# A change to a kernel

A Trainium2 kernel in raw Bass. Each change is traced through the code before it is run; then its result is given, and at the end why.

## The inputs

The reference program's inputs, by name, type and shape:

~~~text
x: float32 [4096, 128]
adj: float32 [4096, 4096]
L0_gnn_kernel: float32 [128, 128]
L0_gnn_bias: float32 [128]
L0_gnn_beta: float32 [4096]
L1_gnn_H_v: float32 [128, 1]
L2_gnn_W: float32 [128, 256]
L2_gnn_b: float32 [128]
L3_gnn_Wq: float32 [128, 128]
L3_gnn_bq: float32 [128]
L3_gnn_Wk: float32 [128, 128]
L3_gnn_bk: float32 [128]
L3_gnn_Wv: float32 [128, 128]
L3_gnn_bv: float32 [128]
L3_gnn_Ws: float32 [128, 128]
L3_gnn_bs: float32 [128]
L3_gnn_Wb: float32 [384, 1]
~~~

## The kernel

This version passes the check below. Parts that the changes do not touch are left out, as marked.

~~~python
from contextlib import ExitStack
import numpy as np
import concourse.bass as bass
from concourse import mybir
F32 = mybir.dt.float32
BF16 = mybir.dt.bfloat16
F16 = mybir.dt.float16
I32 = mybir.dt.int32
ALU = mybir.AluOpType
ACT = mybir.ActivationFunctionType
AX = mybir.AxisListType
P = 128
# ... lines 13 to 20 left out
H = 4
C = P // H
NC = N // P
QC = 4
QW = QC * P
HALF = QC // 2
NP = N // QW
QUADS = T * NP
NBUF = 6
# ... lines 30 to 40 left out
FT = 8
# ... lines 42 to 47 left out
SCALE = float(np.float32(1.0) / np.float32(np.sqrt(C)))
def build(nc, x, adj_rows, k0, b0, beta, hv, w2, b2, wq, bq, wkvs, bkvs, wb, out, h1_table, h2_table, kv_table,
          adj_table, mask_table):
    ctx = ExitStack()
    with ctx:
# ... lines 53 to 85 left out
        work = sb("work", [P, 30592])
# ... lines 87 to 100 left out
        stage = sb("stage", [P, NBUF, QC], I32)
        adj_stage = sb("adj_stage", [P, 2, QC], I32)
        node_flat = sb("node_flat", [P, FLAT * QC], I32)
# ... lines 104 to 128 left out
        adj_flat = sb("adj_flat", [P, FLAT * QC], I32)
        pairs = sb("pairs", [P, 2 * NB + 1], I32)
        last_pair = sb("last_pair", [P, 1], I32)
        ring = work[:, 0:4 * 4096].rearrange("p (q m n) -> p q m n", q=NQ, m=MQ)
        selfterm = work[:, 16384:20480].rearrange("p (t f) -> p t f", t=T)
        degp = work[:, 20480:22528].rearrange("p (q n) -> p q n", q=NQ)
        half_sum = work[:, 16384:18432].rearrange("p (m n) -> p m n", m=MQ // 2)
        quarter_sum = work[:, 18432:19456].rearrange("p (m n) -> p m n", m=MQ // 4)
        hbeta = work[:, 19456:19968].rearrange("p (t f) -> p t f", t=TB)
        upd = work[:, 22528:23040].rearrange("p (t f) -> p t f", t=TB)
        inv = work[:, 23040:23044]
        ag = work[:, 29568:30592].rearrange("p (h c n) -> p h c n", h=4, c=HALF)
        onehot = work[:, 23048:27144].bitcast(F16).rearrange("p (b s m) -> p b s m", b=2, s=P)
        coded = work[:, 27144:29192].bitcast(F16).rearrange("p (b v c m) -> p b v c m", b=2, v=2, c=NC)
        quarters = work[:, 29192:29448].rearrange("p (b s) -> p b s", b=2)
        ac = work[:, 0:3072].rearrange("p (b c n) -> p b c n", b=NBUF, c=QC)
        hg1 = work[:, 3072:6168].rearrange("p (b c f) -> p b c f", b=NBUF, c=QC)
        hg2 = work[:, 2048:4096].rearrange("p (b c f) -> p b c f", b=NBUF2, c=QC)
        kvg = work[:, 0:6144].rearrange("p (b c f) -> p b c f", b=NBUF, c=QC)
        neg = work[:, 6168:6680]
# ... lines 149 to 155 stand in the diff
        outT, hmean = (work[:, 15360 + P * n:15360 + P * n + P] for n in range(2))
        sm = work[:, 15616:16384]
        qs = work[:, 16384:17152].rearrange("p (b n) -> p b n", b=NBUF)
        mk = work[:, 17152:18688].bitcast(BF16).rearrange("p (b n) -> p b n", b=NBUF)
        junks = work[:, 24704:24960].rearrange("p (n f) -> p n f", n=2)
        junk = junks[:, 0, :]
        kvrow = work[:, 6656:7680].rearrange("p (b f) -> p b f", b=TB)
        acc = work[:, 25344:29568].rearrange("p (t f) -> p t f", t=T + 1)
        acc3 = work[:, 25344:29700].rearrange("p (t h c) -> p t h c", t=T + 1, h=H)
        fin = work[:, 8704:12800].rearrange("p (v t f) -> p v t f", v=4, t=FT)
        qT = work[:, 20480:24704]
        xr = h_sb
        rden3 = work[:, 29700:29700 + H * T].rearrange("p (t h) -> p t h", h=H)
        zed3 = work[:, 29956:29956 + T]
        xz = h_wide[:, :, P:P + 1]
        prodw = work[:, 6656:7680].rearrange("p (t f) -> p t f", t=FT)
        ps = ctx.enter_context(nc.psum_tensor("ps", [P, 8, 512], F32))
        ld = sem("ld")
# ... lines 174 to 212 left out
        e_ready = {k: sem(f"e_ready{k}") for k in (1, 3)}
        al_ready = {k: sem(f"al_ready{k}") for k in (1, 3)}
        eT_done = {k: sem(f"eT_done{k}") for k in (1, 3)}
        eT_out = {k: sem(f"eT_out{k}") for k in (1, 3)}
        eT_outd = sem("eT_outd")
        pv_done = {k: sem(f"pv_done{k}") for k in (1, 2, 3)}
        pv_read = {k: sem(f"pv_read{k}") for k in (1, 2, 3)}
        stat_done2 = sem("stat_done2")
        cap_ready = sem("cap_ready")
# ... lines 222 to 226 left out
        kT_out = sem("kT_out")
        s_done = sem("s_done")
        s_read = sem("s_read")
# ... lines 230 to 244 left out
        var_ready = sem("var_ready")
        std_ready = sem("std_ready")
        ht_ready = [sem(f"ht_ready{k}") for k in range(4)]
        tr_done, hT_ready, proj_done = sem("tr_done"), sem("hT_ready"), sem("proj_done")
        post_done = {k: sem(f"post_done{k}") for k in (1, 2, 3)}
        x_full = [sem(f"x_full{i}") for i in range(2)]
        hbeta_ready = sem("hbeta_ready")
        link_sum = sem("link_sum")
        slot_full = [sem(f"slot_full{q}") for q in range(NQ)]
        slot_used = [sem(f"slot_used{q}") for q in range(NQ)]
        slot_summed = [sem(f"slot_summed{q}") for q in range(NQ)]
        agg_done = sem("agg_done")
        agg_out = sem("agg_out")
        up_done = sem("up_done")
        up_used = sem("up_used")
        deg_done = sem("deg_done")
        primed = [flag_ready, flag_ready, slot_seen, agg_out, up_used, up_done, deg_done, place_read,
                  list_read, list_read, list_done, list_done, kT_done, kT_out, s_done, s_read,
                  oT_out, o_done, lgT_ready, lg_done, cap_ready, eT_outd, mk_ready, mk_ready] + [mk_free] * NBUF
        for k in (1, 2, 3):
            primed += [pv_done[k], pv_done[k], pv_read[k], pv_read[k], state_reset[k]]
        for k in (1, 3):
            primed += [mx_ready[k], e_ready[k], e_ready[k], al_ready[k], eT_done[k], eT_out[k]]
        link_ln = sem("link_ln")
        link_up = sem("link_up")
        link_m = sem("link_m")
        link_u = sem("link_u")
        link_w = sem("link_w")
        xs_ready = sem("xs_ready")
        NLD = 15
        def wait(eng, s, value):
            if isinstance(value, int) and value <= 0:
                return
            eng.wait_ge(s, value)
        def settle(eng):
            eng.nop(nofuse=True)
        def each_tile(eng, body, n=T):
            for b in range(TB):
                body(b, b)
            with eng.Fori(1, n // TB) as i:
                for b in range(TB):
                    body(TB * i + b, b)
# ... lines 287 to 300 left out
        def rows_stored(eng, k, t, b):
            wait(eng, row_stored[b], 4 * T * (k - 1) + 4 * (t - b))
        def wide_row(v):
            return v.rearrange("p (a f) -> p a f", a=1).to_broadcast([P, FT, P])
        class Quad:
            def __init__(self, turn, b, bufs=NBUF):
                self.turn, self.b, self.q, self.bufs = turn + b // bufs, b % bufs, bufs * turn + b, bufs
            def ahead(self, n):
                turn = self.turn + (self.b + n) // self.bufs if (self.b + n) // self.bufs else self.turn
                return Quad(turn, (self.b + n) % self.bufs, self.bufs)
        def turns_of(eng):
            return eng.value_load(stepsi[0:1, 0:1], min_val=1, max_val=STEPS)
        def each_quad(eng, body, last=None):
            last = turns_of(eng) if last is None else last
            with eng.Fori(0, last) as i:
                for b in range(NBUF):
                    body(Quad(i, b))
            return last
        def sparse_quads(eng, body, beside=None, between=None):
            for turn in range(FIXED):
                for b in range(NBUF2):
                    body(Quad(turn, b, NBUF2))
# ... lines 323 to 327 left out
            with eng.Fori(FIXED, last) as i:
                for b in range(NBUF2):
                    body(Quad(i, b, NBUF2))
            return last
        def first_sparse(eng):
            return eng.value_load(bounds[0:1, DT:DT + 1], min_val=DT, max_val=DT * NP)
        def quad_of_unit(u):
            return -(-(u + 1 - EARLY) // EACH) - 1
        BUFS = {1: NBUF, 2: NBUF2, 3: NBUF}
        def loads_of_layer_1(g, turns):
            return turns + (1 if g.b < NBUF - 1 else 0)
        def adj_loaded(eng, k, g, turns=None):
            parts = {1: 2, 2: 1, 3: 3}[k]
            copied = 16 if k != 2 and g.b < NBUF - 1 else 0
            done = 32 * loads_of_layer_1(g, turns) - copied if k == 3 else 0
            eng.wait_ge(ac_full[k][g.b], 16 * parts * (g.turn + 1) - copied + done)
        def nodes_gathered(eng, k, g, turns=None):
            done = 16 * QC * loads_of_layer_1(g, turns) if k == 3 else 0
# ... lines 346 to 351 stand in the diff
            def __init__(self, dve, s, per, turn=0):
                self.dve, self.s, self.per, self.base, self.n = dve, s, per, per * turn, 0
            def __call__(self, ins):
                self.n += 1
                assert self.n <= self.per
                ins.then_inc(self.s, 1)
                self.dve.wait_ge(self.s, self.base + self.n)
                settle(self.dve)
            def end(self):
                assert self.n == self.per, self.n
        def adj_block(nb, q):
            return adj_rows[bass.ds(nb * (P * T * TB), P * T * TB), :].rearrange(
                "(p m t) n -> p m (t n)", p=P, m=T)[:, q * MQ:(q + 1) * MQ, :]
        @block.sync
        def _(sp):
            block_rows = adj_block
            for i in range(2):
                tiles = slice(T // 2 * i, T // 2 * (i + 1))
# ... lines 370 to 409 left out
            def adj_read(eng, k, q):
                if k == 3:
                    eng.wait_ge(s_read, H * q + 1)
                else:
                    s, n = {1: (lgT_ready, 1), 2: (pv_done[2], 2)}[k]
                    eng.wait_ge(s, q + n)
            def load_adj(k):
                begin = first_sparse(sp) if k == 2 else 0
                bufs = BUFS[k]
                def load_index(g):
                    sp.dma_start(stage[:, g.b, :], node_flat[:, bass.ds(QC * g.q, QC)]).then_inc(ac_full[k][g.b], 16)
                def load(g):
                    q, b = g.q + begin, g.b
                    if k == 3:
                        t = quad_value(sp, quad_tile, q, T)
                        sp.dma_start(mk[:, b, :], mask_table[bass.ds(q * P, P), :]).then_inc(ac_full[k][b], 16)
                        sp.dma_start(qs[:, b, :], qT[:, bass.ds(t * P, P)]).then_inc(ac_full[k][b], 16)
                        return
                    sp.dma_start(ac[:, b, :, :], adj_table[bass.ds(q * P + P, P), :]
                                 .rearrange("p (c n) -> p c n", c=QC)).then_inc(ac_full[k][b], 16)
                def store_mask(g):
                    sp.wait_ge(mk_ready, g.q + 3)
                    settle(sp)
                    sp.dma_start(mask_table[bass.ds(g.q * P, P), :], mk[:, g.b, :]).then_inc(mk_stored[g.b], 16)
# ... lines 434 to 437 left out
                def step(g):
                    adj_read(sp, k, g.q)
                    if k != 2:
                        load_index(g.ahead(bufs - 1))
                    load(g.ahead(bufs - 1))
# ... lines 443 to 445 left out
                for b in range(bufs - 1):
                    load(Quad(0, b, bufs))
                steps = sparse_quads(sp, step) if k == 2 else each_quad(sp, step)
                if k == 1:
                    end = Quad(steps, 0)
                    sp.wait_ge(mk_ready, end.q + 3)
                    for n in range(NBUF - 1):
                        sp.dma_start(mask_table[bass.ds((end.q + n) * P, P), :], mk[:, 0, :]).then_inc(mk_all, 16)
                    sp.wait_ge(mk_all, 16 * (NBUF - 1))
                    settle(sp)
                for b in range(bufs - 1):
                    adj_loaded(sp, k, Quad(steps, b, bufs), steps)
                    settle(sp)
                return steps
            with sp.Fori(0, 2 * NB) as n:
# ... lines 461 to 463 left out
                end = sp.value_load(pairs[0:1, bass.ds(n + 1, 1)], min_val=1, max_val=QUADS // 2)
                with sp.Fori(first, end) as i:
# ... lines 466 to 478 left out
            for b in range(NBUF - 1):
                nodes_gathered(sp, 1, Quad(turns1, b))
# ... lines 481 to 494 left out
        def _(pool):
            for s in primed:
# ... lines 497 to 528 left out
            def place_quad(i, n):
# ... lines 530 to 532 left out
                nc.gpsimd.tensor_copy(adj_stage[:, n, :], adj_flat[:, bass.ds(2 * QC * i + QC * n, QC)]).then_inc(adj_staged, 1)
# ... lines 534 to 548 left out
            with pool.Fori(0, 2 * NB) as n:
# ... lines 550 to 552 left out
                end = pool.value_load(pairs[0:1, bass.ds(n + 1, 1)], min_val=1, max_val=QUADS // 2)
                with pool.Fori(first, end) as i:
# ... lines 555 to 559 left out
            def gather_nodes(k):
                rows, table = {1: (hg1, h1_table), 2: (hg2, h2_table), 3: (kvg, kv_table)}[k]
# ... lines 562 to 564 left out
                def place_index(g):
                    nc.gpsimd.tensor_copy(stage[:, g.b, :], node_flat[:, bass.ds(QC * (g.q + begin), QC)]).then_inc(first_staged, 1)
                def gather(g):
                    b = g.b
                    if isinstance(g.q, int) and g.q < firsts[k]:
# ... lines 570 to 572 left out
                    else:
                        adj_loaded(pool, k, g, turns)
                    settle(pool)
                    for c in range(QC):
# ... lines 577 to 579 left out
                def step(g):
                    pool.wait_ge(pv_done[k], g.q + 2)
                    gather(g.ahead(bufs - 1))
                for b in range(firsts[k]):
                    place_index(Quad(0, b, bufs))
# ... lines 585 to 588 left out
                for b in range(bufs - 1):
                    gather(Quad(0, b, bufs))
                steps = sparse_quads(pool, step) if k == 2 else each_quad(pool, step, turns)
                for b in range(bufs - 1):
                    nodes_gathered(pool, k, Quad(steps, b, bufs), turns)
# ... lines 594 to 604 left out
        def _(act):
            def normalise(k):
# ... lines 607 to 609 left out
                def relu(t, b):
                    if k in (2, 3):
                        wait(act, tr_done, T * (k - 2) + t - 3)
                    if k == 1:
                        wait(act, mean_done, t - 3)
                        rows_stored(act, k, t, b)
                    to = h_sb[:, t, :] if k == 0 else h_t[:, b, 0:P]
                    nc.scalar.activation(to, x_sb[:, t, :], ACT.Relu, bias=nmean[:, bass.ds(t, 1)],
                                         scale=rstd[:, bass.ds(t, 1)]).then_inc(ht_ready[k], 1)
                def features(t, b):
                    act.wait_ge(tr_done, T * (k - 2) + t + 1)
                    wait(act, proj_done, T * (k - 2) + t - 1)
                    nc.scalar.activation(hT[:, b % 2, :], ps[:, b % 2, 0:P], ACT.Copy).then_inc(hT_ready, 1)
                    if k == 3 and not (isinstance(t, int) and t == 0):
                        queries(t - 1, (b - 1) % TB)
                def queries(t, b):
                    act.wait_ge(proj_done, T * (k - 2) + t + 1)
                    nc.scalar.activation(qT[:, bass.ds(t * P, P)], ps[:, 4 + b % 2, 0:P], ACT.Identity,
                                         bias=bq_sb[:, 0:1]).then_inc(q_out, 1)
# ... lines 629 to 644 left out
            def use_exp():
                nc.scalar.activation(tiny[:, 0:1], ones[:, 0:1], ACT.Exp)
# ... lines 647 to 655 left out
            def see(nb, b, first=False, final=False):
# ... lines 657 to 660 left out
                for t in range(TB):
                    ins = nc.scalar.activation(hbeta[:, t, :], h_sb[:, nb * TB + t, :], ACT.Copy,
                                               scale=beta_sb[:, bass.ds(nb * TB + t, 1)])
# ... lines 664 to 687 left out
            for n in range(BEHIND):
                act.dma_start(adj_table[bass.ds(last * (2 * P) + (n + 1) * P, P), :].rearrange("p (c n) -> p c n", c=QC),
                              zeros[:, :].rearrange("p (a n) -> p a n", a=1).to_broadcast([P, QC, P])).then_inc(adj_pads, 16)
            grown, nbest, alpha, part = (sm[:, 3 + NBUF * n:3 + NBUF * n + NBUF] for n in range(1, 5))
            def exps1(g):
                q, b = g.q, g.b
                act.wait_ge(mx_ready[1], q + 2)
                act.wait_ge(eT_done[1], q + 1)
                act.wait_ge(pv_read[1], q + 1)
                nc.scalar.activation(alpha[:, b:b + 1], grown[:, b:b + 1], ACT.Exp).then_inc(al_ready[1], 1)
                nc.scalar.activation(e1[:, b % 2, :], ps[:, b % 2, :], ACT.Exp, bias=nbest[:, b:b + 1],
                                     accum_out=part[:, b:b + 1]).then_inc(e_ready[1], 1)
            def mask1(g):
                act.wait_ge(mk_free, g.q + 1)
                nc.scalar.activation(mk[:, g.b, :], ps[:, g.b % 2, :], ACT.Relu, bias=half_neg[:, 0:1],
                                     scale=-1.0).then_inc(mk_ready, 1)
            def turned1(g):
                act.wait_ge(eT_done[1], g.q + 2)
                act.wait_ge(pv_done[1], g.q + 2)
                nc.scalar.activation(eT[:, :, 0, :], ps[:, 3, :].rearrange("p (c n) -> p c n", c=QC),
                                     ACT.Copy).then_inc(eT_out[1], 1)
            def step1(g):
                turned1(g)
                exps1(g.ahead(1))
                mask1(g.ahead(1))
            use_exp()
            act.wait_ge(tables_ready, 1)
            exps1(Quad(0, 0))
            mask1(Quad(0, 0))
            each_quad(act, step1)
            normalise(2)
            act.wait_ge(slot_full[1], 16 * (NB + 1))
            settle(act)
            for s in range(2, DB * NQ):
                nb, q = s // NQ, s % NQ
                if nb:
                    act.wait_ge(slot_used[q] if q < NQ - 1 else agg_done, NB + nb)
                    settle(act)
                act.dma_start(ring2[:, q, :, :], adj_block(nb, q)).then_inc(slot_full[q], 16)
                if nb and q == NQ - 1:
                    dense_out(nb - 1)
            dense_out(DB - 1)
            normalise(3)
            def keys(g):
                q, b = g.q, g.b
                act.wait_ge(kT_done, q + 2)
                act.wait_ge(s_done, H * q + 1)
                nc.scalar.activation(kT[:, :], ps[:, 0, :], ACT.Copy).then_inc(kT_out, 1)
            grown3, nbest3, alpha3, part3 = (sm[:, NBUF * H * (n + 1):NBUF * H * (n + 2)].rearrange("p (b h) -> p b h", b=NBUF)
                                             for n in range(1, 5))
            def rescale(g):
                act.wait_ge(mx_ready[3], g.q + 2)
                wait(act, pv_read[3], g.q)
                nc.scalar.activation(alpha3[:, g.b, :], grown3[:, g.b, :], ACT.Exp, scale=SCALE).then_inc(al_ready[3], 1)
# ... lines 742 to 776 stand in the diff
                act.wait_ge(z_ready, i + 1)
                nc.scalar.activation(zeds, zeds, ACT.Exp).then_inc(ez_ready, 1)
            def scale(i):
                act.wait_ge(gate_ready, i + 1)
                for j in range(FT):
                    ins = nc.scalar.activation(fin[:, i, j, :], fin[:, i, j, :], ACT.Copy,
                                               scale=zed3[:, FT * i + j:FT * i + j + 1])
                ins.then_inc(scaled, 1)
            for i in range(GROUPS):
                exps_of(i)
                if i < GROUPS - 1:
                    scale(i)
        @block.vector
        def _(dve):
            def row_stats(k, nb):
                for j in range(TB):
                    ins = nc.vector.bn_stats(stats[:, TB * nb + j, :], x_sb[:, TB * nb + j, :])
                ins.then_inc(stat_done[k], 1)
            def moments(k, count):
# ... lines 796 to 811 left out
                link.end()
                nc.vector.tensor_copy(lnw[:, 0, :], nmean[:, :]).then_inc(ln_ready, 1)
            def node_terms(k):
                def score(t, b):
                    dve.wait_ge(ht_ready[1], t + 1)
                    wait(dve, post_done[1], t)
                    nc.vector.tensor_tensor_reduce(out=junk, in0=h_t[:, b, 0:P], in1=hv_bc[:, :], scale=1.0,
# ... lines 819 to 841 left out
            def place(nb):
# ... lines 843 to 869 left out
                link.end()
# ... lines 871 to 884 left out
            def lists(nb, j):
# ... lines 886 to 888 left out
                place = bass.ds(QC * begin, NC)
# ... lines 890 to 898 left out
                link.end()
            def number_quads():
# ... lines 901 to 925 left out
                link.end()
                nc.vector.tensor_copy(stepsi[:, :], steps[:, :]).then_inc(tables_ready, 1)
                dve.wait_ge(tables_ready, 1)
            def reduce_slot(nb, q):
                dve.wait_ge(slot_full[q], 16 * nb + 16 if not isinstance(nb, int) else 16 * (nb + 1))
# ... lines 931 to 933 left out
                link.end()
# ... lines 935 to 938 left out
            def update(nb):
# ... lines 940 to 953 left out
                link.end()
# ... lines 955 to 998 left out
            link.end()
# ... lines 1000 to 1011 left out
            link.end()
# ... lines 1013 to 1033 left out
            def logits(g):
                q, b = g.q, g.b
                adj_loaded(dve, 1, g)
                nodes_gathered(dve, 1, g)
                dve.wait_ge(lgT_ready, q + 1)
                wait(dve, lg_done, q)
# ... lines 1040 to 1042 left out
                link.end()
                for c in range(QC):
# ... lines 1045 to 1047 left out
            def maxima(g):
# ... lines 1049 to 1055 left out
                link.end()
                nc.vector.scalar_tensor_tensor(grown[:, b:b + 1], old, capped, best[:, b:b + 1], ALU.min, ALU.subtract)
                nc.vector.tensor_scalar(nbest[:, b:b + 1], best[:, b:b + 1], -1.0, None, ALU.mult).then_inc(mx_ready[1], 1)
            def add_up(g):
# ... lines 1060 to 1063 left out
                dve.wait_ge(e_ready[1], q + 3)
                settle(dve)
                nc.vector.scalar_tensor_tensor(total, total, alpha[:, b:b + 1], part[:, b:b + 1], ALU.mult, ALU.add)
                dve.wait_ge(pv_done[1], q + 3)
                settle(dve)
                nc.vector.scalar_tensor_tensor(acc[:, t, :], acc[:, t, :], alpha[:, b:b + 1], ps[:, 4 + b % 4, 0:P], ALU.mult,
                                               ALU.add).then_inc(pv_read[1], 1)
                dve.wait_ge(pv_read[1], q + 3)
                settle(dve)
            def finish1():
# ... lines 1074 to 1085 left out
                link.end()
            def step1(g):
                maxima(g.ahead(1))
                logits(g.ahead(2))
# ... lines 1090 to 1098 left out
            logits(Quad(0, 0))
            maxima(Quad(0, 0))
            logits(Quad(0, 1))
            end = Quad(each_quad(dve, step1), 0)
            dve.wait_ge(e_ready[1], end.q + 3)
# ... lines 1104 to 1108 left out
            def step2(g):
                q, b = g.q, g.b
                t = quad_value(dve, quad_tile, q + begin2, T)
                ahead = g.ahead(NBUF2)
                nodes_gathered(dve, 2, g)
                settle(dve)
                nc.vector.tensor_copy(stage[:, b, :], node_flat[:, bass.ds(QC * (ahead.q + begin2), QC)]).then_inc(staged2, 1)
                dve.wait_ge(pv_done[2], q + 3)
                settle(dve)
                nc.vector.tensor_tensor(acc[:, t, :], acc[:, t, :], ps[:, b, 0:P], ALU.add).then_inc(pv_read[2], 1)
                dve.wait_ge(pv_read[2], q + 3)
# ... lines 1120 to 1123 left out
            link.end()
            for n, rows in enumerate((wkvs_sb, bkvs_bc)):
                ins = nc.vector.tensor_tensor_reduce(out=junks[:, n, :], in0=rows[:, 2 * P:3 * P], in1=wb_bc[:, P:2 * P], scale=1.0,
# ... lines 1127 to 1138 left out
            def dense_added(j):
                for nb in range(DB - 1):
                    if j == quad_of_unit(T * nb + T - 1) + 2:
                        add_block(nb)
            sparse_quads(dve, step2, dense_added, lambda: add_block(DB - 1))
            dve.wait_ge(dense_read, DB)
            with dve.Fori(0, T // FT) as i:
                link = Link(dve, link_e[2], 1, i)
                tiles = bass.ds(FT * i, FT)
                xs = x_sb[:, tiles, :]
                link(nc.vector.scalar_tensor_tensor(xs, acc[:, tiles, :], 0.0, xs, ALU.max, ALU.add))
                link.end()
                for j in range(FT):
                    ins = nc.vector.bn_stats(stats[:, FT * i + j, :], x_sb[:, FT * i + j, :])
                ins.then_inc(stat_done2, 1)
            dve.wait_ge(stat_done2, T // FT + 1)
            moments(3, None)
            node_terms(3)
# ... lines 1157 to 1172 stand in the diff
                q, b = g.q, g.b
                dve.wait_ge(s_read, H * q + H + 1)
                settle(dve)
                nc.vector.tensor_tensor(grown3[:, b, :], capped3[:, b, :], best3[:, b, :], ALU.subtract)
                nc.vector.tensor_scalar(nbest3[:, b, :], best3[:, b, :], -SCALE, None, ALU.mult).then_inc(mx_ready[3], 1)
# ... lines 1178 to 1186 stand in the diff
                heads = acc3[:, bass.ds(t, 1), :, :].rearrange("p t h c -> p (t h) c")
                total = heads[:, :, C:C + 1].rearrange("p h a -> p (h a)")
                link = Link(dve, link_u, 1, q)
                dve.wait_ge(al_ready[3], q + 2)
                dve.wait_ge(e_ready[3], H * q + H + 2)
                settle(dve)
                link(nc.vector.tensor_tensor(heads, heads, per_head(alpha3[:, b, :], C + 1), ALU.mult))
                link.end()
                nc.vector.tensor_tensor(total, total, part3[:, b, :], ALU.add)
                dve.wait_ge(o_done, q + 2)
                settle(dve)
                nc.vector.tensor_tensor(heads[:, :, 0:C], heads[:, :, 0:C], ps[:, 7, P:2 * P].rearrange("p (h c) -> p h c", h=H),
                                        ALU.add).then_inc(pv_read[3], 1)
                dve.wait_ge(pv_read[3], q + 3)
                settle(dve)
            def finish3():
                link = Link(dve, link_e[3], FIN_LINKS)
                def out_of(i):
                    return fin[:, i, :, :]
                def zeds(i):
                    return zed3[:, FT * i:FT * i + FT]
                def outputs(i):
                    tiles = slice(FT * i, FT * i + FT)
                    sums = zeds(i).rearrange("p (t a) -> p t a", a=1)
                    link(nc.vector.tensor_tensor(out_of(i).rearrange("p t (c h) -> p t h c", h=H),
                                                 acc3[:, tiles, :, 0:C],
                                                 rden3[:, tiles, :].rearrange("p t (h a) -> p t h a", a=1)
                                                 .to_broadcast([P, FT, H, C]), ALU.mult))
                    link(nc.vector.tensor_tensor(prodw, out_of(i), wide_row(wb_bc[:, 0:P]), ALU.mult))
                    if i:
                        gate_of(i - 1)
                    link(nc.vector.tensor_reduce(zeds(i), prodw, AX.X, ALU.add))
                    nc.vector.tensor_tensor(sums, sums, xz[:, tiles, :], ALU.add).then_inc(z_ready, 1)
                    nc.vector.tensor_tensor(out_of(i), out_of(i), xr[:, tiles, :], ALU.subtract)
                def gate_of(i):
# ... lines 1222 to 1224 left out
                def blend(i):
                    tiles = slice(FT * i, FT * i + FT)
                    dve.wait_ge(scaled, i + 1)
                    nc.vector.tensor_tensor(x_sb[:, tiles, :], out_of(i), x_sb[:, tiles, :], ALU.add).then_inc(fin_ready, 1)
                def blend_tiles(i):
                    dve.wait_ge(gate_ready, i + 1)
                    for j in range(FT):
                        t = FT * i + j
                        ins = nc.vector.scalar_tensor_tensor(x_sb[:, t, :], fin[:, i, j, :], zed3[:, t:t + 1], x_sb[:, t, :],
                                                             ALU.mult, ALU.add)
                    ins.then_inc(fin_ready, 1)
                link(nc.vector.reciprocal(rden3, acc3[:, 0:T, :, C:C + 1].rearrange("p t h a -> p t (h a)")))
                dve.wait_ge(xs_ready, GROUPS)
                outputs(0)
                for i in range(1, GROUPS):
                    outputs(i)
                    blend(i - 1)
                gate_of(GROUPS - 1)
# ... lines 1243 to 1253 stand in the diff
            dve.wait_ge(state_reset[3], 3)
            nc.vector.tensor_scalar(capped3[:, 0, :], best3[:, NBUF - 1, :], cap[:, 0:1], None, ALU.min).then_inc(cap_ready, 1)
            nc.vector.memset(qT[:, T * P:(T + 1) * P], 0.0).then_inc(post_done[3], 1)
            dve.wait_ge(post_done[3], T)
            for i in range(GROUPS):
                tiles = slice(FT * i, FT * i + FT)
# ... lines 1260 to 1270 stand in the diff
        def _(pe):
            mm = nc.tensor.matmul
            pe.wait_ge(cst, 5)
            pe.wait_ge(iotas, 13)
            def project(k):
                def add_rows(t, b):
                    pe.wait_ge(ht_ready[1], t + 1)
                    mm(ps[:, 6, 0:P], ones[:, :], h_t[:, b, 0:P], start=isinstance(t, int) and t == 0,
                       stop=False).then_inc(mean_done, 1)
                def turn(t, b):
                    pe.wait_ge(ht_ready[k], t + 1)
                    wait(pe, hT_ready, T * (k - 2) + t - 1)
                    nc.tensor.transpose(ps[:, b % 2, 0:P], h_t[:, b, 0:P], ident[:, :]).then_inc(tr_done, 1)
                def multiply(t, b):
                    pe.wait_ge(hT_ready, T * (k - 2) + t + 1)
                    wait(pe, post_done[k], t - 1)
                    rows, bank = hT[:, b % 2, :], 2 + b % 2
                    if k == 2:
                        ins = mm(ps[:, bank, 0:2 * P], rows, w2_sb[:, :, :].rearrange("p a o -> p (a o)"), start=True, stop=True)
                    else:
                        wait(pe, q_out, t - 1)
                        pe.wait_ge(wb_ready, 1)
                        mm(ps[:, bank, 0:3 * P + 1], rows, wkvs_sb[:, :], start=True, stop=True)
                        ins = mm(ps[:, bank + 2, 0:P], wq_sb[:, :], rows, start=True, stop=True)
# ... lines 1295 to 1299 left out
            def places(nb):
# ... lines 1301 to 1303 left out
                mm(ps[:, 5, 128:256], tri[:, :], flags, start=True, stop=True)
                mm(ps[:, 5, 256:384], ones_b[:, :], flags, start=True, stop=True).then_inc(place_done, 1)
            def a_list(nb, j):
# ... lines 1307 to 1309 left out
                for m in range(T):
                    g = m % 4
                    ins = mm(ps[NC * g:NC * g + NC, 7 if j % 2 else 3, 0:P], coded[:, j % 2, 0, :, m], onehot[:, j % 2, :, m],
                             start=(m < 4), stop=(m >= T - 4))
                ins.then_inc(list_done, 1)
            def fold(nb, j):
                pe.wait_ge(list_out, nb * TB + j + 1)
                mm(ps[:, 7 if j % 2 else 3, P:P + NC], quarters[:, j % 2, :], sel[:, :], start=True, stop=True).then_inc(fold_done, 1)
            def block0(nb, last, before):
# ... lines 1319 to 1321 left out
                for q in range(NQ):
                    pe.wait_ge(slot_full[q], 16 * (nb + 1))
                    for m in range(MQ):
                        if last is None:
                            pe.wait_ge(ht_ready[0], q * MQ + m + 1)
                        ins = mm(ps[:, 0, :], h_sb[:, q * MQ + m, :], ring[:, q, m, :],
# ... lines 1328 to 1330 left out
                    else:
                        pe.wait_ge(hbeta_ready, nb + 1)
                        for j in range(TB):
                            ins = mm(ps[:, 0, j * P:(j + 1) * P], hbeta[:, j, :], ident[:, :], start=False, stop=(j == TB - 1))
# ... lines 1335 to 1348 left out
                for j in range(TB):
                    for q in range(NQ):
                        ins = mm(ps[:, 6, j:j + 1], degp[:, q, j * P:(j + 1) * P], ones[:, 0:1],
# ... lines 1352 to 1357 left out
                for j in range(TB):
                    ins = mm(ps[:, 1, j * P:(j + 1) * P], aggT[:, j * P:(j + 1) * P], k0_sb[:, :], start=True, stop=True)
# ... lines 1360 to 1374 left out
            mm(ps[:, 6, 0:P], zeros[:, :], ident[:, :], start=False, stop=True).then_inc(mean_done, 1)
            for n in range(2):
# ... lines 1377 to 1379 left out
                mm(ps[:, 1, 0:3 * P], ones[:, :], qdiag[:, :, :].rearrange("p c n -> p (c n)"), start=True,
                   stop=True).then_inc(qv_done, 1)
            pe.wait_ge(tables_ready, 1)
            def logits(g):
# ... lines 1384 to 1386 left out
                for c in range(QC):
                    ins = nc.tensor.transpose(ps[:, b % 2, c * P:(c + 1) * P], lgT[:, b % 2, c, :], ident[:, :])
                ins.then_inc(lg_done, 1)
            def step1(g):
                q, b = g.q, g.b
                pe.wait_ge(e_ready[1], q + 3)
                pe.wait_ge(eT_out[1], q + 1)
                for c in range(QC):
                    ins = nc.tensor.transpose(ps[:, 3, c * P:(c + 1) * P], e1[:, b % 2, c * P:(c + 1) * P], ident[:, :])
                ins.then_inc(eT_done[1], 1)
                logits(g.ahead(1))
                pe.wait_ge(eT_out[1], q + 2)
                pe.wait_ge(pv_read[1], q + 1)
                nodes_gathered(pe, 1, g)
                for c in range(QC):
                    ins = mm(ps[:, 4 + b % 4, 0:P], eT[:, c, 0, :], hg1[:, b, c, 0:P], start=(c == 0), stop=(c == QC - 1))
                ins.then_inc(pv_done[1], 1)
            logits(Quad(0, 0))
# ... lines 1405 to 1407 left out
            def neighbours(g):
                q, b = g.q, g.b
                adj_loaded(pe, 2, g)
                nodes_gathered(pe, 2, g)
                pe.wait_ge(pv_read[2], q + 1)
                for c in range(QC):
                    ins = mm(ps[:, b, 0:P], ac[:, b, c, :], hg2[:, b, c, :], start=(c == 0), stop=(c == QC - 1))
                ins.then_inc(pv_done[2], 1)
            def dense(u):
# ... lines 1417 to 1420 left out
                ins = mm(ps[:, 4 + nb, :], h_sb[:, m, :], ring2[:, q, m % MQ, :], start=(m == 0), stop=(m == T - 1))
# ... lines 1422 to 1429 left out
                    ins = nc.tensor.transpose(ps[:, 7, j * P:(j + 1) * P], aggT2[:, j * P:(j + 1) * P], ident[:, :])
                ins.then_inc(dense_turned, 1)
            def dense_part(j):
                for nb in range(DB - 1):
                    if j == quad_of_unit(T * nb + T - 1) + 2:
                        turn_block(nb)
                for n in range(EACH):
                    dense(EARLY + EACH * j + n)
            for u in range(EARLY):
                dense(u)
            sparse_quads(pe, neighbours, dense_part, lambda: turn_block(DB - 1))
            project(3)
            pe.wait_ge(post_done[3], T)
            def turn_rows(g):
                q, b = g.q, g.b
                nodes_gathered(pe, 3, g, turns3)
                pe.wait_ge(kT_out, q + 1)
# ... lines 1447 to 1458 stand in the diff
                q, b = g.q, g.b
                pe.wait_ge(e_ready[3], H * q + H + 2)
# ... lines 1461 to 1467 stand in the diff
                q, b = g.q, g.b
                pe.wait_ge(pv_read[3], q + 2)
# ... lines 1470 to 1476 stand in the diff
                pe.wait_ge(oT_out, g.q + 2)
# ... lines 1478 to 1495 stand in the diff
    from concourse.bass_utils import run_bass_kernel_spmd
    i = {n: np.asarray(v) for n, v in inputs.items()}
    blocks = i["adj"].reshape(NB, TB, P, T, P).transpose(0, 4, 3, 1, 2).reshape(ZERO_ROW, P)
    blocks = np.concatenate([blocks, np.zeros((P, P), blocks.dtype)])
    arrays = {
        "x": i["x"], "adj_rows": blocks,
        "k0": i["L0_gnn_kernel"], "b0": i["L0_gnn_bias"], "beta": i["L0_gnn_beta"],
        "hv": i["L1_gnn_H_v"], "w2": np.ascontiguousarray(i["L2_gnn_W"].T), "b2": i["L2_gnn_b"],
        "wq": i["L3_gnn_Wq"], "bq": i["L3_gnn_bq"], "wk": i["L3_gnn_Wk"], "bk": i["L3_gnn_bk"],
        "wv": i["L3_gnn_Wv"], "bv": i["L3_gnn_bv"], "ws": i["L3_gnn_Ws"], "bs": i["L3_gnn_bs"],
        "wb": i["L3_gnn_Wb"],
    }
    nc = bacc.Bacc("TRN2", target_bir_lowering=False, num_devices=1)
    a = {n: nc.dram_tensor("in_" + n, v.shape, mybir.dt.from_np(v.dtype), kind="ExternalInput").ap()
         for n, v in arrays.items()}
    out = nc.dram_tensor("out_x", (N, P), F32, kind="ExternalOutput").ap()
    h1_table, h2_table, kv_table, adj_table = (
# ... lines 1513 to 1520 left out
~~~

## The check

Each version is built for the chip and then run in the instruction-level simulator with its race detector on. The run must end, and the outputs must be finite and agree with the reference within bounds. A version can fail by a data race, a semaphore race, a deadlock, NaN or inf, wrong values, a read of memory that it has not written, or a refusal by the build. The simulator fills memory that was never written with NaN and refuses most reads of bytes that still belong to an earlier tile.

## Change 1, to the kernel above

~~~diff
--- before.py
+++ after.py
@@ -149,7 +149,10 @@
         lgT = work[:, 6680:7704].rearrange("p (b c n) -> p b c n", b=2, c=QC)
         e = work[:, 8704:12800].rearrange("p (b h m) -> p b h m", b=2, h=H)
         e1 = e[:, :, 0, :]
+        e_third = work[:, 18688:20224].rearrange("p (h m) -> p h m", h=H - 1)
+        e_third_last = work[:, 8192:8704]
         eT = work[:, 12800:14848].rearrange("p (c h n) -> p c h n", c=QC, h=H)
+        eT_other = work[:, 6144:8192].rearrange("p (c h n) -> p c h n", c=QC, h=H)
         kT = work[:, 14848:15360]
         ring2 = work[:, 4112:4112 + 4 * 4096].rearrange("p (q m n) -> p q m n", q=NQ, m=MQ)
         aggT2 = work[:, 20496:20496 + BW]
@@ -346,6 +349,14 @@
             eng.wait_ge(hg_full[k][g.b], 16 * QC * (g.turn + 1) + done)
         def half_gathered(eng, i, h):
             eng.wait_ge(ag_full[h], 32 * i + (64 if h % 2 else 32))
+        def e_of(g, h):
+            n = g.b % 3
+            if n < 2:
+                return e[:, n, h, :]
+            return e_third[:, h, :] if h < H - 1 else e_third_last
+        def eT_of(g):
+            return eT_other if g.b % 2 else eT
+        turn_place = {1: 0, 0: 1, 3: 2, 2: 3}
         def quad_value(eng, table, q, most):
             return eng.value_load(table[0:1, bass.ds(q, 1)], min_val=0, max_val=most)
         class Link:
@@ -742,35 +753,42 @@
             def exps3(g, heads):
                 q, b = g.q, g.b
                 act.wait_ge(mx_ready[3], q + 2)
-                wait(act, pv_read[3], q)
+                wait(act, pv_read[3], q - 1)
                 for h in heads:
-                    nc.scalar.activation(e[:, b % 2, h, :], e[:, b % 2, h, :], ACT.Exp, bias=nbest3[:, b, h:h + 1],
+                    nc.scalar.activation(e_of(g, h), e_of(g, h), ACT.Exp, bias=nbest3[:, b, h:h + 1],
                                          scale=SCALE, accum_out=part3[:, b, h:h + 1]).then_inc(e_ready[3], 1)
             def turned3(g, c):
-                act.wait_ge(eT_done[3], QC * g.q + c + 2)
-                act.wait_ge(pv_done[3], g.q + 2)
-                nc.scalar.activation(eT[:, c, :, :], ps[:, 5, :].rearrange("p (h n) -> p h n", h=H),
+                act.wait_ge(eT_done[3], QC * g.q + turn_place[c] + 2)
+                act.wait_ge(pv_done[3], g.q + 1)
+                nc.scalar.activation(eT_of(g)[:, c, :, :], ps[:, 5, :].rearrange("p (h n) -> p h n", h=H),
                                      ACT.Copy).then_inc(eT_out[3], 1)
             def outputs3(g):
                 act.wait_ge(pv_done[3], g.q + 3)
                 act.wait_ge(o_done, g.q + 1)
                 nc.scalar.activation(outT[:, :], ps[:, 7, 0:P], ACT.Copy).then_inc(oT_out, 1)
             def step3(g):
-                turned3(g, 2)
-                exps3(g.ahead(1), (1, 2, 3))
+                keys(g.ahead(4))
+                exps3(g.ahead(2), (1,))
+                outputs3(g)
+                exps3(g.ahead(2), (0,))
                 rescale(g.ahead(1))
-                outputs3(g)
-                turned3(g.ahead(1), 0)
-                keys(g.ahead(3))
-                exps3(g.ahead(2), (0,))
+                turned3(g.ahead(1), 2)
+                exps3(g.ahead(3), (3, 2))
+                turned3(g.ahead(2), 0)
             use_exp()
             keys(Quad(0, 0))
             keys(Quad(0, 1))
-            exps3(Quad(0, 0), range(H))
+            exps3(Quad(0, 0), (3, 2))
+            keys(Quad(0, 2))
+            exps3(Quad(0, 0), (1, 0))
+            exps3(Quad(0, 1), (3, 2))
+            turned3(Quad(0, 0), 0)
+            keys(Quad(0, 3))
+            exps3(Quad(0, 1), (1, 0))
             rescale(Quad(0, 0))
-            turned3(Quad(0, 0), 0)
-            keys(Quad(0, 2))
-            exps3(Quad(0, 1), (0,))
+            turned3(Quad(0, 0), 2)
+            exps3(Quad(0, 2), (3, 2))
+            turned3(Quad(0, 1), 0)
             each_quad(act, step3)
             def exps_of(i):
                 zeds = zed3[:, FT * i:FT * i + FT]
@@ -1157,16 +1175,16 @@
             best3, grown3, nbest3, alpha3, part3, capped3 = (
                 sm[:, NBUF * H * (n + 1):NBUF * H * (n + 2)].rearrange("p (b h) -> p b h", b=NBUF) for n in range(6))
             per_head = (lambda v, n: v.rearrange("p (h a) -> p h a", a=1).to_broadcast([P, H, n]))
-            def scores(g):
-                q, b = g.q, g.b
-                if not isinstance(q, int):
-                    dve.wait_ge(eT_done[3], QC * q - QC + 1)
-                adj_loaded(dve, 3, g, turns3)
-                dve.wait_ge(cap_ready, q + 2)
-                for h in range(H):
+            def scores(g, heads):
+                q, b = g.q, g.b
+                if 0 in heads:
+                    wait(dve, eT_done[3], QC * q - 2 * QC + 1)
+                    adj_loaded(dve, 3, g, turns3)
+                    dve.wait_ge(cap_ready, q + 2)
+                for h in heads:
                     dve.wait_ge(s_done, H * q + h + 2)
                     settle(dve)
-                    nc.vector.tensor_tensor_reduce(out=e[:, b % 2, h, :], in0=ps[:, 1 + h, :], in1=mk[:, b, :], scale=1.0,
+                    nc.vector.tensor_tensor_reduce(out=e_of(g, h), in0=ps[:, 1 + h, :], in1=mk[:, b, :], scale=1.0,
                                                    scalar=capped3[:, b, h:h + 1], op0=ALU.subtract, op1=ALU.max,
                                                    accum_out=best3[:, b, h:h + 1]).then_inc(s_read, 1)
             def maxima3(g):
@@ -1178,9 +1196,9 @@
                 nc.vector.tensor_scalar(capped3[:, (b + 1) % NBUF, :], best3[:, b, :], cap[:, bass.ds(q + 1, 1)], None,
                                         ALU.min).then_inc(cap_ready, 1)
             def turned3(g, c):
-                dve.wait_ge(eT_done[3], QC * g.q + c + 2)
-                dve.wait_ge(pv_done[3], g.q + 2)
-                nc.vector.tensor_copy(eT[:, c, :, :], ps[:, 6, :].rearrange("p (h n) -> p h n", h=H)).then_inc(eT_outd, 1)
+                dve.wait_ge(eT_done[3], QC * g.q + turn_place[c] + 2)
+                dve.wait_ge(pv_done[3], g.q + 1)
+                nc.vector.tensor_copy(eT_of(g)[:, c, :, :], ps[:, 6, :].rearrange("p (h n) -> p h n", h=H)).then_inc(eT_outd, 1)
             def add_up3(g):
                 q, b = g.q, g.b
                 t = quad_value(dve, quad_tile, q, T)
@@ -1243,11 +1261,12 @@
                 blend_tiles(GROUPS - 1)
                 link.end()
             def step3(g):
-                turned3(g, 3)
-                scores(g.ahead(2))
-                maxima3(g.ahead(2))
-                turned3(g.ahead(1), 1)
                 add_up3(g)
+                scores(g.ahead(4), (0,))
+                turned3(g.ahead(2), 1)
+                scores(g.ahead(4), (1, 2, 3))
+                turned3(g.ahead(2), 3)
+                maxima3(g.ahead(4))
             nc.vector.memset(sm[:, NBUF * H:2 * NBUF * H], 0.0)
             dve.wait_ge(state_reset[3], 2)
             nc.vector.memset(acc3[:, :, :, C:C + 1], 1.0).then_inc(state_reset[3], 1)
@@ -1260,11 +1279,17 @@
                 nc.vector.tensor_tensor(x_sb[:, tiles, :], x_sb[:, tiles, :], xr[:, tiles, :], ALU.add).then_inc(xs_ready, 1)
             turns3 = turns_of(dve)
             for b in range(2):
-                scores(Quad(0, b))
+                scores(Quad(0, b), range(H))
                 maxima3(Quad(0, b))
-            turned3(Quad(0, 0), 1)
+            for b in range(2):
+                scores(Quad(0, b + 2), (0,))
+                turned3(Quad(0, b), 1)
+                scores(Quad(0, b + 2), (1, 2, 3))
+                turned3(Quad(0, b), 3)
+                maxima3(Quad(0, b + 2))
             end = Quad(each_quad(dve, step3, turns3), 0)
-            dve.wait_ge(e_ready[3], H * end.q + H + 3)
+            dve.wait_ge(e_ready[3], H * end.q + 3 * H)
+            dve.wait_ge(eT_out[3], 2 * end.q + 4)
             settle(dve)
             finish3()
         @block.tensor
@@ -1447,12 +1472,13 @@
                 for c in range(QC):
                     ins = nc.tensor.transpose(ps[:, 0, c * P:(c + 1) * P], kvg[:, b, c, 0:P], ident[:, :])
                 ins.then_inc(kT_done, 1)
-            def scores(g):
-                q, b = g.q, g.b
-                adj_loaded(pe, 3, g, turns3)
-                pe.wait_ge(kT_out, q + 2)
-                pe.wait_ge(s_read, H * q + 1)
-                for h in range(H):
+            def scores(g, heads):
+                q, b = g.q, g.b
+                if 0 in heads:
+                    adj_loaded(pe, 3, g, turns3)
+                    pe.wait_ge(kT_out, q + 2)
+                for h in heads:
+                    wait(pe, s_read, H * q + h - 2)
                     rows = slice(C * h, C * h + C)
                     mm(ps[:, 1 + h, :], qs[rows, b, :], kT[rows, :], start=True, stop=True).then_inc(s_done, 1)
             def turn_exps(g, chunks):
@@ -1461,7 +1487,7 @@
                 for c in chunks:
                     pe.wait_ge(eT_outd if c % 2 else eT_out[3], 2 * q + c // 2 + 1)
                     for h in range(H):
-                        ins = nc.tensor.transpose(ps[:, 5 + c % 2, h * P:(h + 1) * P], e[:, b % 2, h, c * P:(c + 1) * P],
+                        ins = nc.tensor.transpose(ps[:, 5 + c % 2, h * P:(h + 1) * P], e_of(g, h)[:, c * P:(c + 1) * P],
                                                   ident[:, :])
                     ins.then_inc(eT_done[3], 1)
             def values(g):
@@ -1470,7 +1496,7 @@
                 for c in range(QC):
                     pe.wait_ge(eT_outd if c % 2 else eT_out[3], 2 * q + c // 2 + 2)
                     for h in range(H):
-                        ins = mm(ps[C * h:C * h + C, 7, 0:P], kvg[:, b, c, P + C * h:P + C * h + C], eT[:, c, h, :],
+                        ins = mm(ps[C * h:C * h + C, 7, 0:P], kvg[:, b, c, P + C * h:P + C * h + C], eT_of(g)[:, c, h, :],
                                  start=(c == 0), stop=(c == QC - 1))
                 ins.then_inc(pv_done[3], 1)
             def turn_outputs(g):
@@ -1478,18 +1504,22 @@
                 pe.wait_ge(pv_read[3], g.q + 2)
                 nc.tensor.transpose(ps[:, 7, P:2 * P], outT[:, :], ident[:, :]).then_inc(o_done, 1)
             def step3(g):
-                turn_exps(g, (2, 3))
-                scores(g.ahead(2))
+                turn_rows(g.ahead(4))
                 values(g)
-                turn_exps(g.ahead(1), (0, 1))
-                turn_rows(g.ahead(3))
+                turn_exps(g.ahead(1), (3, 2))
+                scores(g.ahead(4), (0,))
                 turn_outputs(g)
+                scores(g.ahead(4), (1, 2, 3))
+                turn_exps(g.ahead(2), (1, 0))
             turns3 = turns_of(pe)
-            for b in range(2):
+            for b in range(3):
                 turn_rows(Quad(0, b))
-                scores(Quad(0, b))
-            turn_rows(Quad(0, 2))
-            turn_exps(Quad(0, 0), (0, 1))
+                scores(Quad(0, b), range(H))
+            turn_exps(Quad(0, 0), (1, 0))
+            turn_rows(Quad(0, 3))
+            turn_exps(Quad(0, 0), (3, 2))
+            scores(Quad(0, 3), range(H))
+            turn_exps(Quad(0, 1), (1, 0))
             each_quad(pe, step3, turns3)
 def kernel(**inputs):
     import concourse.bacc as bacc
~~~

### Trace

1. Hunks in order. (a) New views `e_third` 18688:20224, `e_third_last` 8192:8704, `eT_other` 6144:8192. (b) `e_of` picks one of three by `g.b % 3`, `eT_of` by parity, and `turn_place` gives the transpose order 1,0,3,2. (c) ACT: looser `pv_read` and `pv_done` waits, heads split, new `step3` and prologue. (d) DVE `scores(g, heads)` with an `eT_done` wait two quads back. (e) DVE `turned3`. (f) DVE `step3`. (g) DVE prologue and the two final waits. (h) PE `scores` with a per-head `s_read` wait. (i) `e_of` in `turn_exps`, `eT_of` in `values`. (j) PE `step3` and prologue. Banks touched are 0 to 7.

2. Do the new views overlap live bytes? `kvg` ends at 6144 and `mk` at 18688 (17152 + 1536). `e` starts at 8704 and `qT` at 20480. Besides views of earlier layers, among them `neg`, `lgT` and `ring2`, the ranges 6144:8704 and 18688:20224 meet only `kvrow` and later `prodw`. `ring2` is read by `dense` on PE, before `project(3)` and so before the first `s_done`. `kvrow` (6656:7680) is stored to the kv table before it can be gathered, and eT_other's first write is downstream of gather, kT, scores, exps and transposes. The wait ahead of the gather is in lines left out. `prodw` is taken up in step 9.

3. Primed counts for layer 3: `eT_done`, `eT_out`, `eT_outd`, `s_done`, `s_read`, `kT_done`, `kT_out`, `mx_ready`, `al_ready`, `oT_out`, `o_done` and `cap_ready` are 1; `e_ready`, `pv_done` and `pv_read` are 2. NBUF is 6, so `b % 3` and `b % 2` equal q % 3 and q % 2 across the wrap.

4. Can DVE overwrite an e buffer still being transposed? `wait(dve, eT_done[3], QC * q - 2 * QC + 1)` at q=3 is 5, meaning four groups, all of quad 0, which is what shares buffer 0. PE order is 0:(1,0), 0:(3,2), 1:(1,0), then per step (g+1):(3,2), (g+2):(1,0), so quads finish in order. At q=2 the value is 1 (primed), and buffer 2 is new. At q=10 it is 33, quads 0..7. Each transpose waits on `e_ready` at H*q+H+2, four exps per quad in ACT's order, so ACT has finished with the buffer too.

5. Does the 1,0,3,2 order match the copies? `turned3` waits for 4q + place + 2. For q=0: chunk 1 at 2, chunk 0 at 3, chunk 3 at 4, chunk 2 at 5; with the prime these are transposes 1 to 4. PE, before reusing bank 5 or 6, waits for 2q + c//2 + 1: chunk 0 of q=1 needs 3, both ACT copies of quad 0. ACT emits (0,0),(0,2),(1,0), then (g+1,2),(g+2,0); DVE emits 1 then 3 per quad. `values` waits for 2q + c//2 + 2, matching. The eT write waits `pv_done` q+1, so values 0..q-2 are done, and q-2 is the previous user of that parity. No PSUM collision remains on 5 or 6.

6. Score banks: `wait(pe, s_read, H * q + h - 2)` at q=1, h=0 is 2, one DVE score, head 0 of quad 0. At q=5, h=3 it is 21, 20 scores, through (4,3). At q=0, h=3 it is 1. DVE goes 0, then 1,2,3, so counts follow heads. `kT` is rewritten only after `s_done` H*q+1, all of the preceding quad. Bank 7: `values` waits add_up(q-1), `turn_outputs` waits `oT_out`, and `outputs3` waits `pv_done`, so each access is ordered.

7. Prologue, does it deadlock? PE's scores(2) needs keys(2), which follows exps(0,(3,2)), which needs maxima(0); DVE has that after scores(0). turn_exps(0,(1,0)) needs exps(0,(1,0)), next on ACT. DVE meanwhile does scores(2,0) and then (0,1). turn_exps(0,(3,2)) needs DVE's (0,1) and ACT's (0,0), both available; ACT's exps(1,(3,2)) needs maxima(1), done. keys(3) needs turn_rows(3), issued before, and scores(2). DVE scores(3,0) then meets `eT_done` 5. DVE's (1,1) needs turn_exps(1,(1,0)), after scores(3) on PE. DVE's (1,3) needs eT_done 8, which comes in PE's step 0 after values(0); its inputs (0,0) to (0,3) are all copied, and chunk 3 needs only DVE's (1,1). It proceeds.

8. Middle step g. DVE add_up(g) waits turn_outputs(g), which needs outputs(g), after ACT's keys(g+4) and exps(g+2,1). keys(g+4) needs turn_rows(g+4), first on PE, and scores(g+3), a step earlier. PE before `turn_outputs` needs (g+3,0) read and (g+1,0) copied, both earlier. DVE's (g+2,1) needs PE's scores(g+4,(1,2,3)), whose `s_read` needs are quad g+3. DVE's (g+2,3) needs PE's step g+1 past values(g+1): add_up(g) is done, (g+1,2) is copied by ACT in step g and (g+1,3) by DVE in step g-1. PE does not need maxima(g+4) there. The cycle is open everywhere.
   Loads: turn_rows(g+4) needs pool step g-1, which waits values(g-2). SP loads slot q-1 after `s_read` 4q+1, all of scores(q-1). Both are free.
   Small slots: exps(q) writes `part3` with add_up through q-4 done, and the old user is q-6. maxima(g+4) overwrites slot g-2 of `grown3` and `nbest3`; DVE's add_up(g-2) had waited `al_ready` and `e_ready` for it.

9. Exit: ACT exps total 10 + 4·end, plus 2 primed, equals 4·end + 12, the wait `H * end.q + 3 * H`. ACT copies total 3 + 2·end, plus 1, equals 2·end + 4, the other wait. Could `fin` or `prodw` still race with PE? The last ACT copy, (end+1,0), follows PE's last transpose, so e is no longer read. The last eT_other reader is values(end-1), before add_up(end-1). Closed.

10. Run-ahead past the end reaches end+3, while loads reach end+4 and pad masks cover five quads. maxima(end+3) reads `cap[:, bass.ds(q + 1, 1)]` at end+4, where formerly end+2 was the furthest. The width and fill of `cap` are in lines left out, so this stays open; nothing printed shows a shortage.

11. Operands: every new view is fp32 SBUF and free-contiguous per head; DVE still takes one PSUM input. The Trainium skill's PSUM page demands guarding by bank and quadrant, which steps 5 and 6 meet. DVE's in-order s_read and ACT's own counters have one producer each after priming, so no semaphore ambiguity arises.

12. Weighing: all printed counts agree and no cycle was found. The riskiest access is the third e buffer rewritten by DVE, closed by `wait(dve, eT_done[3], QC * q - 2 * QC + 1)`. The residue is the unseen `cap` extent. The forecast is a pass.

Verdict before the run: it passes the check (chance of passing: 83 in 100).

### Result

The version deadlocked.

~~~text
DeadlockException: Deadlock detected!
simulate(): machine quiescent with 17 timeline(s) still parked — deadlock:
  core 0 I-10280: parked on SemWait { wait: SyncWait { sync_type: semaphore, id: 97, ant_name: Some("barrier_Pool_Activation_PE_DVE_SP_release"), wait_mode: sem_ge_imm, wait_value: Some(1), wait_reg: None }, receive_overhead_ns: 12 }
  core 0 I-10286: parked on SemWait { wait: SyncWait { sync_type: semaphore, id: 96, ant_name: Some("barrier_Pool_Activation_PE_DVE_SP_gather"), wait_mode: sem_ge_imm, wait_value: Some(4), wait_reg: None }, receive_overhead_ns: 8 }
  core 0 I-1323: parked on SemWait { wait: SyncWait { sync_type: semaphore, id: 206, ant_name: Some("fin_ready"), wait_mode: sem_ge_imm, wait_value: Some(1), wait_reg: None }, receive_overhead_ns: 0 }
  core 0 I-4456: parked on SemWait { wait: SyncWait { sync_type: semaphore, id: 207, ant_name: Some("z_ready"), wait_mode: sem_ge_imm, wait_value: Some(1), wait_reg: None }, receive_overhead_ns: 8 }
[cut]
~~~

## Trying a fix

The printed part of the message (it is cut) shows waits for `z_ready` 1 and `fin_ready` 1. `exps_of(0)` waits for `z_ready` only after ACT's quad loop, so that loop ended and `finish3` never signalled. DVE's last step, g = end-1, calls `turned3(g.ahead(2), 3)`, which waits for `eT_done[3]` at 4(end+1)+2+2 = 4·end+8. PE supplies six groups in its prologue and four a step, which with the prime makes 4·end+7. Its last group is chunk 0 of end+1; chunks 3 and 2 would belong to a step end that never runs. The new DVE `step3` and prologue take chunk 3 one step too early. A repair must copy chunk 3 of g+1 in step g, before chunk 1 of g+2. An extra PE epilogue would add reads of `e` beside `fin`.

~~~diff
--- before.py
+++ after.py
@@ -1264,7 +1264,7 @@
                 add_up3(g)
                 scores(g.ahead(4), (0,))
+                turned3(g.ahead(1), 3)
                 turned3(g.ahead(2), 1)
                 scores(g.ahead(4), (1, 2, 3))
-                turned3(g.ahead(2), 3)
                 maxima3(g.ahead(4))
             nc.vector.memset(sm[:, NBUF * H:2 * NBUF * H], 0.0)
@@ -1286,5 +1286,6 @@
                 turned3(Quad(0, b), 1)
                 scores(Quad(0, b + 2), (1, 2, 3))
-                turned3(Quad(0, b), 3)
+                if b == 0:
+                    turned3(Quad(0, b), 3)
                 maxima3(Quad(0, b + 2))
             end = Quad(each_quad(dve, step3, turns3), 0)
~~~

DVE copies become (0,1), (0,3), (1,1), then (g+1,3), (g+2,1). The last needs `eT_done[3]` 4·end+6, below PE's 4·end+7. PE's chunk 1 of g+2 waits for (g+1,3), copied just before; `values(g+1)` finds both odd copies ready. The `pv_done` waits still protect each `eT` parity, and `finish3` still waits for ACT's last copy. The remaining risk is a fault hidden behind the stall, chiefly the unprinted extent or fill of `cap` at end+4; it weighs little. Chance of passing: 86 in 100.

The patched version passed the check.

The pass confirms the count: DVE in the patched version asks last for `eT_done[3]` at 4·end + 6, within PE's total, and the check met no second fault; it was not run on a chip. The word "must" in the try is too strong. By the printed counts, a PE epilogue that turns only chunk 3 of end+1 would also feed DVE's last wait, and its reads of `e` would end before `finish3`; that version was not run. The patch cures the fault. All new buffers, waits and staggered scores stay; only chunk 3's copy moves to the step in which PE turns that chunk, with no wait added. No other printed place needs the same mending.

## Why change 1 failed

The rule is the code's arithmetic: a `wait_ge` above the final count of a semaphore that is never lowered, as here, never passes, so a chip would hang too (not run). Every copy that DVE asks for on its last trip must have its transpose among those that PE issues in its prologue, its loop or an epilogue. Before the change this held: DVE's last request was `turned3(g.ahead(1), 1)`, supplied by PE's last `turn_exps(g.ahead(1), (0, 1))`.

The trace in hindsight. Step 8 held the fact and missed its consequence: "DVE's (g+2,3) needs PE's step g+1". It then concluded "The cycle is open everywhere", assuming that a step g + 1 always follows. At g = end − 1 none does. Step 9 took up the exit but balanced only ACT's exps and ACT's copies against the two final waits; DVE's own last `turned3` was never set against PE's total, though the printed code gives both. Step 7 had already seen that DVE's (1,3) comes from PE's step 0, which is the same offset at the front. Step 12's "all printed counts agree" falls with this. The `cap` question of step 10 did not cause this result, and the patched version, which keeps the same reach, passed.

To carry over. When a change re-staggers a software-pipelined loop across engines, set each engine's last-trip waits against the producer's final semaphore count, since a wait fed by the producer's next step has no feeder on the last trip unless an epilogue supplies it.
